# A change to a kernel

A Trainium2 kernel in raw Bass. Each change is traced through the code before it is run; then its result is given, and at the end why.

## The inputs

The reference program's inputs, by name, type and shape:

~~~text
L0_attn_x: float32 [4, 1024, 256]
L0_attn_w_qkv: float32 [768, 256]
L0_attn_w_out: float32 [256, 256]
L0_ffn_wqkv: float32 [2, 256, 1536]
L0_ffn_q_scale: float32 [2, 64]
L0_ffn_k_scale: float32 [2, 64]
L0_ffn_wo: float32 [2, 512, 256]
L0_ffn_ln_g: float32 [2, 256]
L0_ffn_ln_b: float32 [2, 256]
L0_ffn_w1: float32 [2, 256, 1364]
L0_ffn_b1: float32 [2, 1364]
L0_ffn_w2: float32 [2, 682, 256]
L0_ffn_b2: float32 [2, 256]
~~~

## The kernel

This version passes the check below. Parts that the changes do not touch are left out, as marked.

~~~python
from contextlib import ExitStack
import numpy as np
import concourse.bass as bass
from concourse import mybir
F32 = mybir.dt.float32
F32R = mybir.dt.float32r
ALU = mybir.AluOpType
ACT = mybir.ActivationFunctionType
AX_X = mybir.AxisListType.X
P = 128
B, L, D = 4, 1024, 256
KD = D // P
# ... lines 13 to 19 stand in the diff
def flat(ap):
    return ap.rearrange("o p n -> (o p) n")
def apart(eng, passed):
    eng.sem_inc(passed, 1)
def prepare_tokens(nc, wt, x, wqkv_t, rope, ident_in, xnt, qs_dram, ks_dram, v_dram, stored):
    with ExitStack() as ctx:
        sb = lambda n, s, d=F32: ctx.enter_context(nc.sbuf_tensor(n, s, d))
        ps = lambda n, s: ctx.enter_context(nc.psum_tensor(n, s, F32))
        sem = lambda n: ctx.enter_context(nc.semaphore(n))
        ident = sb("a_ident", [P, P])
        wqkv = sb("a_wqkv", [P, KD, 3 * D])
        table = sb("a_rope", [P, TILES, 2, G_DIM])
# ... lines 32 to 34 left out
        half = sb("half", [P, 4])
# ... lines 36 to 42 left out
        v_sb = sb("v_sb", [P, 2, 4, D])
# ... lines 44 to 47 left out
        dve_passed, pool_passed = sem("a_dve_passed"), sem("a_pool_passed")
# ... lines 49 to 68 left out
        with nc.Block() as block:
            @block.sync
            def _(sp):
                def load(i, c):
                    src = x[bass.ds(i, 1), c * CH:(c + 1) * CH, :].rearrange("o (t p) n -> p (o t) n", p=P)
                    sp.dma_start(x_in[:, c, :, :], src).then_inc(x_loaded[c], 16)
                def store(i, c):
                    sp.wait_ge(low_done, 8 * i + 4 * c + 4)
                    for part, dram in ((0, qs_dram), (1, ks_dram)):
                        for f in range(KD):
                            dst = dram[bass.ds(2 * i + f, 1), :, :, :, c * CH:(c + 1) * CH].rearrange("o h d s n -> (o h d) s n")
                            sp.dma_start(dst, split[:, c, 2 * part + f, :, :].bitcast(F32)).then_inc(stored[c], 16)
                    sp.wait_ge(v_copied, 8 * i + 4 * c + 4)
                    for f in range(KD):
                        dst = v_dram[bass.ds(2 * i + f, 1), c * 4:c * 4 + 4, :, :].rearrange("o t p n -> p (o t) n")
                        sp.dma_start(dst, v_sb[:, c, :, f * P:(f + 1) * P]).then_inc(stored[c], 16)
                load(0, 0)
# ... lines 86 to 88 left out
                load(0, 1)
                def load_next(i):
                    for c in range(2):
                        sp.wait_ge(xn_done, 8 * i + 4 * c + 4)
                        load(i + 1, c)
                load_next(0)
                with sp.Fori(0, B - 2) as i:
# ... lines 96 to 98 left out
                for i in (B - 2, B - 1):
# ... lines 100 to 102 left out
            def _(pool):
                nc.gpsimd.memset(half[:, :], -0.5).then_inc(half_set, 1)
                nc.gpsimd.memset(xnt[:, :, :, 0:1], 0.0).then_inc(half_set, 1)
                pool.wait_ge(half_set, 2)
                def inverse_deviation(i, c):
                    pool.wait_ge(moments_done, 8 * i + 4 * c + 4)
                    apart(pool, pool_passed)
                    nc.gpsimd.tensor_scalar(rstd[:, c, :], moments[:, c, :, 1], EPS, None, ALU.add).then_inc(eps_added, 1)
                    pool.wait_ge(eps_added, 2 * i + c + 1)
                    nc.gpsimd.tensor_tensor(rstd[:, c, :], rstd[:, c, :], half[:, :], ALU.pow).then_inc(rstd_done, 1)
                def body(i, last):
                    for c in range(2):
                        pool.wait_ge(xs_done, 4 * i + 2 * c + 2)
                        apart(pool, pool_passed)
                        for k in range(KD):
                            nc.gpsimd.tensor_copy(xnt[:, k, bass.ds(2 * i + c, 1), 1:].rearrange("p o n -> p (o n)"),
                                                  xs[:, c, k, :]).then_inc(xnt_done, 1)
                        if c == 0:
                            nc.gpsimd.tensor_copy(xnt[:, :, bass.ds(2 * i + 1, 1), 0:1].rearrange("p k o n -> p k (o n)"),
                                                  xs[:, 0, :, CH - 1:]).then_inc(xnt_done, 1)
                        for t in range(4 * c, 4 * c + 4):
# ... lines 124 to 126 left out
                            elif not isinstance(i, int) or i:
# ... lines 128 to 130 left out
                            if not last and t in (1, 4):
# ... lines 132 to 138 left out
                with pool.Fori(1, B - 1) as i:
                    body(i, False)
                body(B - 1, True)
            @block.vector
            def _(dve):
                def normalise(i, c):
# ... lines 145 to 148 left out
                    apart(dve, dve_passed)
# ... lines 150 to 158 left out
                def rotate(i, t, first):
# ... lines 160 to 162 left out
                    src = ps_qk[t % 2][:, :].rearrange("p (h n) -> p h n", n=G_DIM)
                    cos = table[:, t, 0, :].rearrange("p (o n) -> p o n", o=1).broadcast_to([P, 2 * G_HEADS, G_DIM])
                    sin = table[:, t, 1, :].rearrange("p (o n) -> p o n", o=1)
                    a = roped[:, t % 2, :].rearrange("p (h n) -> p h n", n=G_DIM)
                    r = turned[:, t % 2, :].rearrange("p (h n) -> p h n", n=G_DIM)
                    hd = G_DIM // 2
                    nc.vector.tensor_tensor(a, src, cos, ALU.mult)
                    nc.vector.tensor_tensor(r[:, :, 0:hd], src[:, :, hd:], sin[:, :, 0:hd].broadcast_to([P, 2 * G_HEADS, hd]), ALU.mult)
                    nc.vector.tensor_tensor(r[:, :, hd:], src[:, :, 0:hd], sin[:, :, hd:].broadcast_to([P, 2 * G_HEADS, hd]),
                                            ALU.mult).then_inc(rope_sin, 1)
                def low(i, t):
                    dve.wait_ge(high_done, 8 * i + t + 1)
                    c, s = t // 4, slice((t % 4) * P, (t % 4 + 1) * P)
                    nc.vector.tensor_tensor(split[:, c, :, 1, s], ps_t[t % 2][:, :].rearrange("p (f n) -> p f n", f=4),
                                            split[:, c, :, 0, s], ALU.subtract).then_inc(low_done, 1)
                def body(i, first, last):
                    for t in range(TILES):
# ... lines 180 to 184 left out
                        if not last and t in (1, 4):
                            normalise(i + 1, t // 4)
                        if not last and t in (3, 6):
                            scale(i + 1, t // 4, True)
                    if last:
# ... lines 190 to 196 left out
                with dve.Fori(1, B - 1) as i:
                    body(i, False, False)
                body(B - 1, False, True)
            @block.scalar
            def _(act):
# ... lines 202 to 208 left out
                def body(i, first, last):
                    if first:
                        take_x(i, 0, True)
                    for t in range(TILES):
                        c = t // 4
                        if t % 4 == 0 and not first:
                            act.wait_ge(stored[c], 16 * STORES * i)
# ... lines 216 to 219 left out
                        if t == TILES - 1 and not last:
# ... lines 221 to 225 left out
                with act.Fori(1, B - 1) as i:
                    body(i, False, False)
                body(B - 1, False, True)
            @block.tensor
            def _(pe):
                def turn_x(i, c, first):
# ... lines 232 to 234 left out
                    for k in range(KD):
                        for t in range(4):
                            mm = nc.tensor.transpose(ps_x[k][:, t * P:(t + 1) * P], xn[:, c, t, k * P:(k + 1) * P], ident[:, :])
                        mm.then_inc(x_turned, 1)
                def project(i, t, first):
                    c, s = t // 4, slice((t % 4) * P, (t % 4 + 1) * P)
# ... lines 241 to 245 left out
                    for k in range(KD):
                        mm = nc.tensor.matmul(ps_qk[t % 2][:, :], xs[:, c, k, s], wqkv[:, k, 0:2 * D], start=(k == 0), stop=(k == KD - 1))
                    mm.then_inc(qk_mm, 1)
                    for k in range(KD):
                        mm = nc.tensor.matmul(ps_v[t % 2][:, 0:D], xs[:, c, k, s], wqkv[:, k, 2 * D:], start=(k == 0), stop=(k == KD - 1))
                    mm.then_inc(v_mm, 1)
                def turn_qk(i, t, first):
# ... lines 253 to 255 left out
                    for f in range(4):
                        mm = nc.tensor.transpose(ps_t[t % 2][:, f * P:(f + 1) * P], qkr[:, t % 2, f * P:(f + 1) * P], ident[:, :])
                    mm.then_inc(qk_turned, 1)
                def body(i, first, last):
                    if first:
                        turn_x(i, 0, True)
                    for t in range(TILES):
# ... lines 263 to 265 left out
                        if t == TILES - 1 and not last:
# ... lines 267 to 271 left out
                    if last:
                        turn_qk(i, TILES - 1, False)
                pe.wait_ge(consts_in, 48)
                body(0, True, False)
                with pe.Fori(1, B - 1) as i:
                    body(i, False, False)
                body(B - 1, False, True)
def global_attention(nc, wt, ident_in, qs_dram, ks_dram, v_dram, stored, o_dram):
    with ExitStack() as ctx:
        sb = lambda n, s, d=F32: ctx.enter_context(nc.sbuf_tensor(n, s, d))
# ... lines 282 to 298 stand in the diff
        max_hl = sb("max_hl", [P, 2, 2, TILES], F32R)
        max_rows = sb("max_rows", [4 * TILES, P])
        ps_st = [ps(f"ps_st{j}", [P, L]) for j in range(2)]
        ps_m = [ps(f"ps_m{k}", [P, CH]) for k in range(3)]
        ps_o = ps("ps_o", [P, CH])
        pool_passed = sem("g_pool_passed")
        ident_loaded = sem("g_ident_loaded")
        v_ones = sem("v_ones")
        k_ones = sem("k_ones")
# ... lines 308 to 314 stand in the diff
        max_high = sem("max_high")
        split_done = sem("split_done")
        turned = sem("turned_maxima")
        rows_out = sem("rows_out")
        rows_in = [sem(f"rows_in{u}") for u in range(NB)]
        st_ready = sem("st_ready")
        exp_done = sem("exp_done")
        pv_done = sem("pv_done")
        o_copied = sem("o_copied")
        o_stored = [sem(f"o_stored{c}") for c in range(2)]
        HALF = 2 * TILES
        USES = 2 * HALF
        LEAD = USES + HALF
# ... lines 328 to 333 stand in the diff
            return ps_m[place(base, k) % M_BANKS]
        def before(base, k):
            return USES % M_BANKS if place(base, k) < USES % M_BANKS else M_BANKS
# ... lines 337 to 358 stand in the diff
                    dst = o_dram[bass.ds(NB * i + u, 1), :, :].rearrange("o p n -> (o p) n")
                    sp.dma_start(dst, o_sb[:, u % 2, :]).then_inc(o_stored[u % 2], 16)
                def body(i, first, last):
                    for u in range(NB):
                        if u:
                            store_o(i, u - 1)
                        elif not first:
                            store_o(i - 1, NB - 1)
                        if u < NB - 1:
                            place_rows(i, u + 1)
                        elif not last:
                            place_rows(i + 1, 0)
                        if not last:
                            if u == 0:
                                sp.wait_ge(v_placed, TILES * (i + 1))
                                load_v(i + 1)
                            sp.wait_ge(st_ready, 2 * TILES * (NB * i + u) + 2 * TILES)
                            load(i + 1, u)
                    if last:
# ... lines 378 to 390 stand in the diff
                place_rows(0, 0)
                wt.load_small(nc, sp)
                wt.load_wo(sp, 0)
                wt.load_w2(sp, 0)
                sp.wait_ge(wt.raw, 32)
                wt.load_wqkv(sp, 0)
                wt.load_w1(sp, 0)
                body(0, True, False)
                with sp.Fori(1, ITERS - 1) as i:
                    body(i, False, False)
                body(ITERS - 1, False, True)
                for c in range(2):
# ... lines 403 to 417 stand in the diff
                    pool.wait_ge(v_loaded, 16 * i + 16)
                    apart(pool, pool_passed)
                    nc.gpsimd.tensor_copy(v_st[:, kt, :, 1:1 + G_DIM], v_in[:, kt, :].rearrange("p (e n) -> p e n", n=G_DIM)).then_inc(v_placed, 1)
                def split_maxima(n):
                    pool.wait_ge(max_found, n + 1)
                    if not isinstance(n, int) or n:
                        pool.wait_ge(turned, n)
                    nc.gpsimd.tensor_tensor(max_hl[:, :, 0, :], row_max[:, :, :], zeros[:, :, :], ALU.add).then_inc(max_high, 1)
                    pool.wait_ge(max_high, n + 1)
                    nc.gpsimd.tensor_tensor(max_hl[:, :, 1, :], row_max[:, :, :], max_hl[:, :, 0, :], ALU.subtract).then_inc(split_done, 1)
                def body(i, last):
# ... lines 429 to 455 stand in the diff
                    place_v(0, kt)
                split_maxima(0)
                body(0, False)
                with pool.Fori(1, ITERS - 1) as i:
                    body(i, False)
                body(ITERS - 1, True)
            @block.tensor
            def _(pe):
# ... lines 464 to 497 stand in the diff
                        pe.wait_ge(o_copied, n)
                    for j in range(2):
                        for h in range(2):
                            r = 32 * (2 * j + h)
                            mm = nc.tensor.matmul(ps_o[r:r + 32, :], v_st[:, kt, 2 * u + j, :],
                                                  probs[:, kt % 4, j, h * CH:(h + 1) * CH], start=(kt == 0), stop=(kt == TILES - 1))
                    mm.then_inc(pv_done, 1)
                def body(i, first, last):
                    for u in range(NB):
                        n = NB * i + u
                        base = LEAD + USES * n
                        i1, u1 = (i, u + 1) if u + 1 < NB else (i + 1, 0)
                        i2, u2 = (i, u + 2) if u + 2 < NB else (i + 1, u + 2 - NB)
                        more1, more2 = not last or u + 1 < NB, not last or u + 2 < NB
# ... lines 512 to 532 stand in the diff
                                product(n, kt - 1, u)
                            elif u:
# ... lines 535 to 542 stand in the diff
                    half_maxima(0, HALF * half, 0, 0, half)
                pe.wait_ge(ident_loaded, 16)
                turn_maxima(-1, 0)
                half_maxima(0, USES, 0, 1, 0)
                body(0, True, False)
                with pe.Fori(1, ITERS - 1) as i:
                    body(i, False, False)
                body(ITERS - 1, False, True)
            @block.vector
            def _(dve):
# ... lines 553 to 559 stand in the diff
                    if not isinstance(n, int) or n:
                        dve.wait_ge(split_done, n)
                    nc.vector.tensor_reduce(row_max[:, :, :], maxima[:, par, :, :, :], AX_X, ALU.max).then_inc(max_found, 1)
                def body(i, last):
                    for u in range(NB):
                        n = NB * i + u
                        base = LEAD + USES * n
                        if not last or u + 1 < NB:
                            take_maxima(base, 0, (u + 1) % 2, 4, 4)
                        if not last or u + 2 < NB:
                            take_maxima(base, HALF, u % 2, 0)
                        if not last or u + 1 < NB:
# ... lines 572 to 589 stand in the diff
                body(ITERS - 1, True)
            @block.scalar
            def _(act):
                def take_rows(n, i, u):
                    act.wait_ge(turned, n + 1)
                    if u:
                        act.wait_ge(rows_in[u - 1], 32 * i + 32)
                    elif not isinstance(i, int) or i:
                        act.wait_ge(rows_in[NB - 1], 32 * i)
                    nc.scalar.copy(max_rows[:, :], ps_st[0][0:4 * TILES, 0:P]).then_inc(rows_out, 1)
                def copy_o(n, i, u):
                    act.wait_ge(pv_done, TILES * (n + 1))
                    if not isinstance(i, int) or 2 * i + u // 2:
                        act.wait_ge(o_stored[u % 2], 16 * (2 * i + u // 2))
                    nc.scalar.copy(o_sb[:, u % 2, :], ps_o[:, :]).then_inc(o_copied, 1)
                def body(i, first, last):
                    for u in range(NB):
                        n = NB * i + u
                        for kt in range(TILES):
                            for j in range(2):
                                act.wait_ge(st_ready, 2 * TILES * n + 2 * kt + j + 1)
                                if not isinstance(n, int) or TILES * n + kt >= 4:
                                    act.wait_ge(pv_done, TILES * n + kt - 3)
                                nc.scalar.activation(probs[:, kt % 4, j, :], ps_st[j][:, :], ACT.Exp,
                                                     scale=float(G_DIM) ** -0.5).then_inc(exp_done, 1)
                            if kt == TURN - 1 and (not last or u + 1 < NB):
                                take_rows(n + 1, i if u + 1 < NB else i + 1, (u + 1) % NB)
                            if kt == 0:
# ... lines 618 to 621 left out
                    if last:
                        copy_o(NB * i + NB - 1, i, NB - 1)
                for c in range(2):
                    act.wait_ge(stored[c], 16 * STORES * B)
# ... lines 626 to 631 left out
HEADS, HDIM = 8, 64
INNER = HEADS * HDIM
HID = int(D * 4 * 2 / 3)
CHUNKS = B * L // CH
WPC = CH // P
WINDOWS = CHUNKS * WPC
FT = HID // P
TAIL = HID - FT * P
TAIL_AT = 64
# ... lines 641 to 643 left out
class Weights:
    def __init__(self, ctx, nc, wqkv, wo, ln_g, ln_b, w1, b1, w2, b2, mask_in, ident_in):
        sb = lambda n, s, d=F32: ctx.enter_context(nc.sbuf_tensor(n, s, d))
        per = lambda n, s: [sb(f"{n}{l}", s) for l in range(DEPTH)]
        sem = lambda n: ctx.enter_context(nc.semaphore(n))
        self.dram = dict(wqkv=wqkv, wo=wo, ln_g=ln_g, ln_b=ln_b, w1=w1, b1=b1, w2=w2, b2=b2, mask=mask_in, ident=ident_in)
# ... lines 650 to 661 left out
        self.w1_dram = nc.dram_tensor("w1_raw", (DEPTH, D, 2 * HID), F32, kind="Internal").ap()
# ... lines 663 to 679 left out
    def copy_raw(self, sp):
        sp.dma_start(self.wqkv_dram, self.dram["wqkv"]).then_inc(self.raw, 16)
        sp.dma_start(self.w1_dram, self.dram["w1"]).then_inc(self.raw, 16)
    def load_wqkv(self, sp, l):
        sp.dma_start(self.wqkv[1][:, :, :].bitcast(F32), self.wqkv_dram[l].rearrange("(k p) n -> p k n", p=P)).then_inc(self.wqkv_in, 16)
    def load_wo(self, sp, l):
        sp.dma_start(self.wo[:, :, :], self.dram["wo"][l].rearrange("(k p) n -> p k n", p=P)).then_inc(self.wo_in, 16)
    def load_w1(self, sp, l):
        for k in range(KD):
            rows = self.w1_dram[l, k * P:(k + 1) * P, :]
            dst = self.w1[1][:, k, :].bitcast(F32)
            for to, start, n in ((0, HID, FT * P), (FT * P, 0, FT * P), (2 * FT * P, HID + FT * P, TAIL), (2 * FT * P + TAIL_AT, FT * P, TAIL)):
                sp.dma_start(dst[:, to:to + n], rows[:, start:start + n]).then_inc(self.w1_in, 16)
    def load_w2(self, sp, l):
        w2 = self.dram["w2"]
        sp.dma_start(self.w2[:, 0:FT, :], w2[l, 0:FT * P, :].rearrange("(k p) n -> p k n", p=P)).then_inc(self.w2_in, 16)
        sp.dma_start(self.w2[TAIL_AT:TAIL_AT + TAIL, FT, :], w2[l, FT * P:, :]).then_inc(self.w2_in, 16)
    def split_part(self, nc, pool, part):
        k, (w, loaded, count, high, low) = part % 2, ((self.wqkv, self.wqkv_in, 16, self.wqkv_high, self.wqkv_low),
                                                     (self.w1, self.w1_in, self.W1_LOADS, self.w1_high, self.w1_low))[part // 2]
        pool.wait_ge(loaded, count)
        nc.gpsimd.tensor_copy(w[0][:, k, :], w[1][:, k, :].bitcast(F32)).then_inc(high, 1)
        pool.wait_ge(high, k + 1)
        nc.gpsimd.tensor_tensor(w[1][:, k, :], w[1][:, k, :].bitcast(F32), w[0][:, k, :], ALU.subtract).then_inc(low, 1)
        pool.wait_ge(low, k + 1)
    def load_small(self, nc, sp):
        get = lambda dst, src: sp.dma_start(dst, src).then_inc(self.small_in, 16)
        b1, b2, ln_g, ln_b = (self.dram[n] for n in ("b1", "b2", "ln_g", "ln_b"))
        get(self.ident[:, :], self.dram["ident"])
        get(self.mask[:, 0:2, :], self.dram["mask"][0:2].rearrange("s p n -> p s n"))
        get(self.mask[:, 3, :], self.dram["mask"][2])
# ... lines 711 to 719 left out
def local_layers(nc, wt, xpos, q_scale, k_scale, xnt):
    with ExitStack() as ctx:
        sb = lambda n, s, d=F32: ctx.enter_context(nc.sbuf_tensor(n, s, d))
        ps = lambda n: ctx.enter_context(nc.psum_tensor(n, [P, CH], F32))
        sem = lambda n: ctx.enter_context(nc.semaphore(n))
# ... lines 725 to 737 left out
        probs = sb("l_probs", [P, HEADS, 2 * P])
# ... lines 739 to 753 left out
        dve_passed, pool_passed = sem("l_dve_passed"), sem("l_pool_passed")
# ... lines 755 to 773 left out
        exp_done = sem("l_exp_done")
# ... lines 775 to 790 left out
        PT, TQ, TK, SC = 0, 4, 5, 6
        def ring_use(W, r):
            return 5 * W - 7 + r // 2
        USES = (9, 8)
        WO, MEAN, GATE, W2 = 0, 1, 2, 7
        TAILS = 7
# ... lines 797 to 799 left out
        def run(eng, body, prepare=None):
            for g, la, lf, weights in PLAN:
                if weights and weights[0] == "wqkv" and prepare:
                    prepare(*weights)
                if isinstance(g, int):
# ... lines 805 to 809 left out
        def parts(g, w):
            if not isinstance(g, int):
# ... lines 812 to 818 left out
        with nc.Block() as block:
            @block.gpsimd
            def _(pool):
# ... lines 822 to 830 left out
                def body(g, la, lf, before_hidden=None):
                    for w in range(WPC):
# ... lines 833 to 836 left out
                        apart(pool, pool_passed)
# ... lines 838 to 844 left out
                        if not isinstance(g, int) or W:
                            pool.wait_ge(ring_ready[TK % 2], ring_use(W, TK) + 1)
                        nc.gpsimd.tensor_tensor(qk_n[:, :, :].rearrange("p s (h n) -> p (s h) n", n=HDIM),
                                                rope_a[:, :, :].rearrange("p s (h n) -> p (s h) n", n=HDIM),
                                                inv_norm[:, :].unsqueeze(2).broadcast_to([P, 2 * HEADS, HDIM]),
# ... lines 850 to 852 left out
            def _(pe):
                def project(g, w, la):
# ... lines 855 to 857 left out
                    for n, (bank, done, free) in enumerate(((ps_q, q_mm, roped), (ps_k, k_mm, roped), (ps_v, v_mm, v_out))):
                        if not isinstance(g, int) or W:
                            pe.wait_ge(free, W)
                        for e, (k, a, b) in enumerate(THREE):
                            mm = nc.tensor.matmul(bank[:, :], h[a][:, k, w * P:(w + 1) * P], wt.wqkv[b][:, k, n * INNER:(n + 1) * INNER],
                                                  start=(e == 0), stop=(e == len(THREE) - 1))
                        mm.then_inc(done, 1)
                def ring_wait(W, r):
                    if not isinstance(W, int) or ring_use(W, r) > 0:
                        pe.wait_ge(ring_taken[r % 2], ring_use(W, r))
                def turn_probs(W, p):
                    pe.wait_ge(p_ready, 4 * (W - 2) + p + 1)
                    ring_wait(W, PT + p)
                    for j in range(2):
                        for s in range(2):
                            mm = nc.tensor.transpose(ring[(PT + p) % 2][:, (2 * j + s) * P:(2 * j + s + 1) * P],
                                                     probs[:, 2 * p + j, s * P:(s + 1) * P], wt.ident[:, :])
                    mm.then_inc(ring_ready[(PT + p) % 2], 1)
                def values(W, w, p):
                    ws = (w - 2) % WPC
                    pe.wait_ge(ring_taken[(PT + p) % 2], ring_use(W, PT + p) + 1)
                    if p == 0 and (not isinstance(W, int) or W > 2):
                        pe.wait_ge(o_out, W - 2)
                    for s, slot in enumerate(((ws - 1) % WPC, ws)):
                        for j in range(2):
                            head = 2 * p + j
                            mm = nc.tensor.matmul(ps_o[j * HDIM:(j + 1) * HDIM, p * P:(p + 1) * P],
                                                  v_ring[:, slot, head * HDIM:(head + 1) * HDIM], p_turned[:, p % 2, j, s, :],
                                                  start=(s == 0), stop=(s == 1))
                    if p == HEADS // 2 - 1:
                        mm.then_inc(pv_mm, 1)
                def turn_qk(W, s):
# ... lines 890 to 892 left out
                    for p in range(HEADS // 2):
                        mm = nc.tensor.transpose(ring[r % 2][:, p * P:(p + 1) * P], qk_n[:, s, p * P:(p + 1) * P], wt.ident[:, :])
                    mm.then_inc(ring_ready[r % 2], 1)
                def scores(W, w):
                    ws = (w - 1) % WPC
                    pe.wait_ge(ring_taken[TQ % 2], ring_use(W, TQ) + 1)
                    pe.wait_ge(ring_taken[TK % 2], ring_use(W, TK) + 1)
                    for p in range(HEADS // 2):
                        r = SC + p
                        ring_wait(W, r)
                        for j in range(2):
                            out = ring[r % 2][:, 2 * j * P:(2 * j + 2) * P]
                            if ws:
                                mm = nc.tensor.matmul(out, q_pad[j][:, p, :], k_ring[:, p, (ws - 1) * P:(ws + 1) * P], start=True, stop=True)
                            else:
                                nc.tensor.matmul(out[:, 0:P], q_pad[j][:, p, :], k_ring[:, p, (WPC - 1) * P:], start=True, stop=True)
                                mm = nc.tensor.matmul(out[:, P:], q_pad[j][:, p, :], k_ring[:, p, 0:P], start=True, stop=True)
                        mm.then_inc(ring_ready[r % 2], 1)
                def ffn_fill(g, bank, use, operands):
                    if not isinstance(g, int) or (g - 2) * USES[bank] + use > 0:
                        pe.wait_ge(ffn_taken[bank], (g - 2) * USES[bank] + use)
                    for n, (a, b) in enumerate(operands):
                        mm = nc.tensor.matmul(ffn[bank][:, :], a, b, start=(n == 0), stop=(n == len(operands) - 1))
                    mm.then_inc(ffn_ready[bank], 1)
                def output_product(g, lf):
                    pe.wait_ge(o_out, WPC * (g - 1))
                    for m in range(KD):
                        ffn_fill(g, m, WO, [(wt.wo[:, p, m * P:(m + 1) * P], o_ring[:, bass.ds(g % 2, 1), p, :].rearrange("p o n -> p (o n)"))
                                            for p in range(HEADS // 2)])
                def shifted(src):
                    return src[:, 0, 1:], src[:, 1, 0:CH]
# ... lines 924 to 930 left out
                def hidden_tile(g, lf, f):
                    if f == 0:
                        pe.wait_ge(normed, KD * (g - 1))
                    for bank in range(2):
# ... lines 935 to 1003 left out
            def _(sp):
                load_tables = lambda l: sp.dma_start(tables[l][:, :, :, :], xpos.rearrange("(t p) s n -> p t s n", p=P)).then_inc(tables_in[l], 16)
                load_tables(0)
                for s, scale in enumerate((q_scale, k_scale)):
                    sp.dma_start(scales[:, :, s, :], scale.unsqueeze(0).broadcast_to([P, DEPTH, HDIM])).then_inc(scales_in, 16)
# ... lines 1009 to 1020 left out
            def _(act):
                def head_squares(W):
                    for s, (bank, mm) in enumerate(((ps_q, q_mm), (ps_k, k_mm))):
                        act.wait_ge(mm, W + 1)
                        if not isinstance(W, int) or W:
                            act.wait_ge(added, W)
                        nc.scalar.activation(rope_b[:, s, :], bank[:, :], ACT.Square).then_inc(squared, 1)
# ... lines 1028 to 1046 left out
                def exponentials(W):
                    for head in range(HEADS):
# ... lines 1049 to 1051 left out
                        nc.scalar.activation(probs[:, head, :], probs[:, head, :], ACT.Exp, bias=neg_max[:, head:head + 1], scale=-1.0,
                                             accum_out=total[:, head:head + 1]).then_inc(exp_done, 1)
# ... lines 1054 to 1123 left out
            def _(dve):
                def take_h(g, n):
                    if not isinstance(g, int) or g:
                        dve.wait_ge(v_mm, WPC * g)
                    src = lambda k, s: xnt[:, k, bass.ds(n, 1), s].rearrange("p o n -> p (o n)")
                    cols = (slice(1, 1 + CH), slice(0, CH))
                    for k in range(KD):
                        nc.vector.tensor_copy(h[0][:, k, :], src(k, cols[k])).then_inc(h_high, 1)
                    for k in range(KD):
                        dve.wait_ge(h_high, KD * g + k + 1)
                        nc.vector.tensor_tensor(h[1][:, k, :], src(k, cols[k]), h[0][:, k, :], ALU.subtract).then_inc(h_ready, 1)
# ... lines 1135 to 1153 left out
                def mask_and_max(g, w, pairs):
# ... lines 1155 to 1160 left out
                    for head in range(2 * pairs.start, 2 * pairs.stop):
# ... lines 1162 to 1165 left out
                        src = ring[r % 2][:, (head % 2) * 2 * P:(head % 2 + 1) * 2 * P]
# ... lines 1167 to 1169 left out
                def normalise(W):
                    dve.wait_ge(exp_done, HEADS * W)
                    nc.vector.reciprocal(inv_total[:, :], total[:, :]).then_inc(inv_total_done, 1)
                    dve.wait_ge(inv_total_done, W)
                    for p in range(HEADS // 2):
                        for j in range(2):
                            head = 2 * p + j
# ... lines 1177 to 1180 left out
                def add_attention(g, n):
                    nc.vector.tensor_scalar(mid[:, :, 0:1], mid[:, :, CH:CH + 1], wt.parity[:, bass.ds(g % 2, 1)], None, ALU.mult).then_inc(carried, 1)
# ... lines 1183 to 1208 left out
                def hidden_tile(g, lf, f):
# ... lines 1210 to 1213 left out
                    rows, bank, use = (slice(0, P), 1, GATE + f) if f < FT else (slice(TAIL_AT, TAIL_AT + TAIL), 0, TAILS)
                    dve.wait_ge(ffn_ready[bank], (g - 2) * USES[bank] + use + 1)
                    nc.vector.scalar_tensor_tensor(out=hidden[rows, f, :], in0=ffn[bank][rows, :], scalar=wt.b1[lf][rows, 0, f:f + 1],
                                                   in1=gate[rows, f % 2, :], op0=ALU.add, op1=ALU.mult).then_inc(ffn_taken[bank], 1)
# ... lines 1218 to 1221 left out
                def carry(g, n):
                    for m in range(KD):
                        dve.wait_ge(ffn_taken[1 - m], (g - 2) * USES[1 - m] + W2 + m + 1)
                    nc.vector.tensor_scalar(xnt[:, :, bass.ds((n + 1) % CHUNKS, 1), 0:1].rearrange("p k o n -> p k (o n)"),
                                            xnt[:, :, bass.ds(n, 1), CH:CH + 1].rearrange("p k o n -> p k (o n)"),
                                            wt.parity[:, bass.ds((g + 1) % 2, 1)], None, ALU.mult).then_inc(x_out, 1)
                def body(g, la, lf, before_hidden=None):
                    n = g - 2 - CHUNKS * lf if lf is not None else None
                    for w in range(WPC):
# ... lines 1231 to 1233 left out
                        if w == 0 and (not isinstance(g, int) or g < LAST):
                            nc.vector.tensor_copy(wt.mask[:, 2:3, :], wt.mask[:, bass.ds(g % 2, 1), :]).then_inc(mask_picked, 1)
# ... lines 1236 to 1282 left out
                def scale_tables(l):
                    half = HDIM // 2
# ... lines 1285 to 1297 left out
def combine(nc, x, w_out_t, ident_in, spread_in, xnt, o_dram, out):
    with ExitStack() as ctx:
        sb = lambda n, s: ctx.enter_context(nc.sbuf_tensor(n, s, F32))
        ps = lambda n: ctx.enter_context(nc.psum_tensor(n, [P, CH], F32))
        sem = lambda n: ctx.enter_context(nc.semaphore(n))
# ... lines 1303 to 1331 left out
        with nc.Block() as block:
            @block.sync
            def _(sp):
                def load_sums(b):
                    src = o_dram.rearrange("(b u) (s r) n -> b (u s) r n", b=B, r=2 * G_DIM)[bass.ds(b, 1), :, 0, :].rearrange("o g n -> (o g) n")
                    sp.dma_start(sums[:, :], src).then_inc(sums_in, 16)
                def load_o(b, c):
                    for f in range(KD):
                        src = o_dram.rearrange("(i u) (j h r) n -> i h (u j) r n", u=4, j=2, h=2)
                        src = src[bass.ds(2 * b + f, 1), c, :, 1:1 + G_DIM, :].rearrange("o g r n -> (o g) r n")
                        sp.dma_start(o_in[:, c, f, :], src).then_inc(chunk_in[c], 16)
                def load_x(b, c):
                    src = x[bass.ds(b, 1), c * CH:(c + 1) * CH, :].rearrange("o (t p) n -> p (o t) n", p=P)
                    sp.dma_start(x_in[:, c, :, :], src).then_inc(x_arrived[c], 16)
                def store(b, c):
                    sp.wait_ge(summed, 4 * b + 2 * c + 2)
                    dst = out[bass.ds(b, 1), c * CH:(c + 1) * CH, :].rearrange("o (t p) n -> p (o t) n", p=P)
                    sp.dma_start(dst, result[:, c, :, :]).then_inc(out_stored[c], 16)
# ... lines 1350 to 1369 left out
                for c in range(2):
                    sp.wait_ge(out_stored[c], 16 * B)
# ... lines 1372 to 1380 left out
            def _(dve):
# ... lines 1382 to 1386 left out
                def invert(b):
                    dve.wait_ge(sums_in, 16 * (b + 1))
                    nc.vector.reciprocal(inv_sums[0:SUMS, bass.ds(b % 2, 1), :].rearrange("p o n -> p (o n)"), sums[:, :]).then_inc(inverted, 1)
# ... lines 1390 to 1421 left out
            def _(pe):
# ... lines 1423 to 1429 left out
                def project(b, c, first):
# ... lines 1431 to 1433 left out
                    for m in range(KD):
                        for f in range(KD):
                            mm = nc.tensor.matmul(ps_s[m][:, :], w_out[:, f, m * P:(m + 1) * P], o_n[:, c, f, :], start=(f == 0), stop=(f == KD - 1))
                        mm.then_inc(s_ready, 1)
                def turn(b, c, first):
# ... lines 1439 to 1441 left out
                    for m in range(2):
                        for t in range(2):
                            for k in range(KD):
                                s = slice((2 * m + t) * P, (2 * m + t + 1) * P)
                                mm = nc.tensor.transpose(ps_t[c][m][:, t * D + k * P:t * D + (k + 1) * P], gated[:, c, k, s], ident[:, :])
                        mm.then_inc(turned_back, 1)
# ... lines 1448 to 1461 left out
def rope_table():
    half = G_DIM // 2
# ... lines 1464 to 1467 left out
def xpos_table():
# ... lines 1469 to 1471 left out
    base = (idx.astype(np.float64) + 0.4 * HDIM) / (1.4 * HDIM)
# ... lines 1473 to 1484 left out
def gated_attention_kernel(nc, x, w_qkv_t, w_out_t, wqkv, q_scale, k_scale, wo, ln_g, ln_b, w1, b1, w2, b2,
                           rope, xpos, masks, ident, spread, out):
    with ExitStack() as ctx:
        internal = lambda n, s: nc.dram_tensor(n, s, F32, kind="Internal").ap()
        xnt = ctx.enter_context(nc.sbuf_tensor("xnt", [P, KD, CHUNKS, 1 + CH], F32))
        qs_dram = internal("qs", (2 * B, 8, G_DIM, 2, L))
        ks_dram = internal("ks", (2 * B, 8, G_DIM, 2, L))
        v_dram = internal("v", (2 * B, TILES, P, P))
        o_dram = internal("o", (UNITS, P, CH))
        stored = [ctx.enter_context(nc.semaphore(f"stored{c}")) for c in range(2)]
# ... lines 1495 to 1524 left out
~~~

## The check

Each version is built for the chip and then run in the instruction-level simulator with its race detector on. The run must end, and the outputs must be finite and agree with the reference within bounds. A version can fail by a data race, a semaphore race, a deadlock, NaN or inf, wrong values, a read of memory that it has not written, or a refusal by the build. The simulator fills memory that was never written with NaN and refuses most reads of bytes that still belong to an earlier tile.

## Change 1, to the kernel above

~~~diff
--- before.py
+++ after.py
@@ -13,7 +13,6 @@
 TILES = L // P
 G_HEADS, G_DIM = 16, 16
 UNITS = B * G_HEADS // 2
-SPLIT = 4 * G_DIM
 CH = 512
 EPS = 1e-5
 STORES = 2 * KD + KD
@@ -282,17 +281,13 @@
         ps = lambda n, s: ctx.enter_context(nc.psum_tensor(n, s, F32))
         sem = lambda n: ctx.enter_context(nc.semaphore(n))
         NB = 4
-        ROWS = SPLIT + 2
-        PADDED = 96
+        BLOCK, PAIRS, TERMS, ROWS = 4 * G_DIM, 2 * G_DIM, 3 * G_DIM, 3 * G_DIM + 2
         ident = sb("g_ident", [P, P])
-        stacks = lambda u: [[sb(f"{n}_st{u}{j}", [PADDED, L], F32R) for j in range(2)] for n in "qk"]
-        first_stacks = [stacks(u) for u in range(2)]
+        q_st, k_st = zip(*[[sb(f"{n}_st{u}", [2 * BLOCK, L], F32R) for n in "qk"] for u in range(NB)])
         v_st = sb("v_st", [P, TILES, 2 * NB, 2 * G_DIM])
         v_in = sb("v_in", [P, TILES, P])
         probs = sb("probs", [P, 4, 2, L])
         o_sb = sb("o_sb", [P, 2, CH])
-        last_stacks = stacks(NB - 1)
-        q_st, k_st = zip(*(first_stacks + [stacks(u) for u in range(2, NB - 1)] + [last_stacks]))
         maxima = sb("maxima", [P, 2, 2, TILES, 2])
         row_max = sb("row_max", [P, 2, TILES])
         zeros = sb("zeros", [P, 2, TILES])
@@ -308,7 +303,6 @@
         qk_in = [sem(f"qk_in{u}") for u in range(NB)]
         v_loaded = sem("v_loaded")
         v_placed = sem("v_placed")
-        rows_zeroed = sem("rows_zeroed")
         m_ready = sem("m_ready")
         m_used = sem("m_used")
         max_found = sem("max_found")
@@ -328,6 +322,11 @@
         M_BANKS = 3
         TURN = 6
         ITERS = UNITS // NB
+        LOADS = 16 * 8
+        def side(e):
+            return 1 - e // 2 % 2
+        def rows(j, n):
+            return slice(BLOCK * j, BLOCK * j + n)
         def place(base, k):
             return (base + HALF + k) % USES if isinstance(base, int) else k
         def bank(base, k):
@@ -337,22 +336,25 @@
         with nc.Block() as block:
             @block.sync
             def _(sp):
-                def load(i, u):
+                def load(i, u, first=False):
                     for j in range(2):
-                        head = 2 * u + j
+                        head, at = 2 * u + j, BLOCK * j
                         src = qs_dram[bass.ds(i, 1), head, :, :, :].rearrange("o d s n -> (o d s) n")
-                        sp.dma_start(q_st[u][j][0:SPLIT, :].bitcast(F32),
-                                     src.unsqueeze(0).broadcast_to([2, 2 * G_DIM, L])).then_inc(qk_in[u], 16)
-                        for s in range(2):
-                            src = ks_dram[bass.ds(i, 1), head, :, s, :].rearrange("o d n -> (o d) n")
-                            sp.dma_start(k_st[u][j][2 * s * G_DIM:2 * (s + 1) * G_DIM, :].bitcast(F32),
-                                         src.unsqueeze(1).broadcast_to([G_DIM, 2, L])).then_inc(qk_in[u], 16)
+                        sp.dma_start(q_st[u][at:at + PAIRS, :].bitcast(F32), src).then_inc(qk_in[u], 16)
+                        src = ks_dram[bass.ds(i, 1), head, :, 0, :].rearrange("o d n -> (o d) n")
+                        sp.dma_start(k_st[u][at:at + PAIRS, :].bitcast(F32),
+                                     src.unsqueeze(1).broadcast_to([G_DIM, 2, L])).then_inc(qk_in[u], 16)
+                        if first:
+                            sp.wait_ge(k_ones, 2 * u + j + 1)
+                        for dst, dram, s in ((q_st, qs_dram, 0), (k_st, ks_dram, 1)):
+                            src = dram[bass.ds(i, 1), head, :, s, :].rearrange("o d n -> (o d) n")
+                            sp.dma_start(dst[u][at + PAIRS:at + TERMS, :].bitcast(F32), src).then_inc(qk_in[u], 16)
                 def load_v(i):
                     sp.dma_start(v_in[:, :, :], v_dram[bass.ds(i, 1), :, :, :].rearrange("o t p n -> p (o t) n")).then_inc(v_loaded, 16)
                 def place_rows(i, u):
                     sp.wait_ge(rows_out, NB * i + u + 1)
                     for j in range(2):
-                        sp.dma_start(q_st[u][j][SPLIT:ROWS, :].bitcast(F32),
+                        sp.dma_start(q_st[u][BLOCK * j + TERMS:BLOCK * j + ROWS, :].bitcast(F32),
                                      max_rows[j * 2 * TILES:(j + 1) * 2 * TILES, :]).then_inc(rows_in[u], 16)
                 def store_o(i, u):
                     sp.wait_ge(o_copied, NB * i + u + 1)
@@ -378,13 +380,12 @@
                         store_o(i, NB - 1)
                 for c in range(2):
                     sp.wait_ge(stored[c], 16 * STORES * (B - 1))
-                for u in range(NB - 1):
-                    load(0, u)
+                for u in range(NB):
+                    load(0, u, True)
                     if u == 0:
                         sp.dma_start(ident[:, :], ident_in).then_inc(ident_loaded, 16)
                 for c in range(2):
                     sp.wait_ge(stored[c], 16 * STORES * B)
-                load(0, NB - 1)
                 load_v(0)
                 sp.wait_ge(wt.set, wt.SETS)
                 wt.copy_raw(sp)
@@ -403,15 +404,6 @@
                     sp.wait_ge(o_stored[c], UNITS // 2 * 16)
             @block.gpsimd
             def _(pool):
-                def zero_rows(u, end):
-                    for j in range(2):
-                        nc.gpsimd.memset(q_st[u][j][SPLIT:end, :].bitcast(F32), 0.0).then_inc(rows_zeroed, 1)
-                for u in range(NB):
-                    if u == NB - 1:
-                        for c in range(2):
-                            pool.wait_ge(stored[c], 16 * STORES * B)
-                    zero_rows(u, PADDED)
-                pool.wait_ge(rows_zeroed, 2 * NB)
                 for cols in (slice(0, 1), slice(1 + G_DIM, 2 * G_DIM)):
                     nc.gpsimd.memset(v_st[:, :, :, cols], 1.0).then_inc(v_ones, 1)
                 def place_v(i, kt):
@@ -429,27 +421,16 @@
                     for u in range(NB):
                         n = NB * i + u
                         if not last or u + 1 < NB:
-                            pool.wait_ge(rows_zeroed, 2 * UNITS if last else 2 * (NB + n))
                             pool.wait_ge(v_placed, TILES * (i + 1))
                             split_maxima(n + 1)
                         if not last:
+                            pool.wait_ge(split_done, n + 2)
+                            if isinstance(i, int):
+                                wt.split_part(nc, pool, u)
                             if u == NB - 1:
-                                for kt in range(TILES - 1):
+                                for kt in range(TILES):
                                     pool.wait_ge(pv_done, TILES * n + kt + 1)
                                     place_v(i + 1, kt)
-                            pool.wait_ge(st_ready, 2 * TILES * n + 2 * TILES)
-                            pool.wait_ge(split_done, n + 2)
-                            if u == NB - 1:
-                                pool.wait_ge(v_placed, TILES * (i + 2) - 1)
-                            apart(pool, pool_passed)
-                            zero_rows(u, ROWS)
-                            if isinstance(i, int):
-                                pool.wait_ge(rows_zeroed, 2 * (NB + n + 1))
-                                wt.split_part(nc, pool, u)
-                            if u == NB - 1:
-                                pool.wait_ge(pv_done, TILES * n + TILES)
-                                pool.wait_ge(rows_zeroed, 2 * (NB + n + 1))
-                                place_v(i + 1, TILES - 1)
                 nc.gpsimd.memset(zeros[:, :, :], 0.0).then_inc(v_ones, 1)
                 pool.wait_ge(v_ones, 3)
                 for kt in range(TILES):
@@ -464,34 +445,36 @@
                 def maxima_scores(base, use, u, qt, j, h):
                     if not isinstance(base, int) or base + use >= M_BANKS:
                         pe.wait_ge(m_used, base + use + 1 - before(base, use))
-                    nc.tensor.matmul(bank(base, use)[:, :], q_st[u][j][:, qt * P:(qt + 1) * P],
-                                     k_st[u][j][:, h * CH:(h + 1) * CH], start=True, stop=True).then_inc(m_ready, 1)
+                    r = rows(j, TERMS)
+                    nc.tensor.matmul(bank(base, use)[:, :], q_st[u][r, qt * P:(qt + 1) * P],
+                                     k_st[u][r, h * CH:(h + 1) * CH], start=True, stop=True).then_inc(m_ready, 1)
                 def operands_in(i, u):
                     if isinstance(i, int) and i == 0:
                         pe.wait_ge(k_ones, 2 * (u + 1))
-                    pe.wait_ge(qk_in[u], 96 * i + 96)
-                    pe.wait_ge(rows_zeroed, 2 * (NB * i + u) + 2)
+                    pe.wait_ge(qk_in[u], LOADS * i + LOADS)
                 def half_maxima(base, k, i, u, half):
                     if half == 0:
                         operands_in(i, u)
                     for n in range(HALF):
-                        maxima_scores(base, k + n, u, 4 * half + n // 4, n // 2 % 2, n % 2)
+                        maxima_scores(base, k + n, u, 4 * half + n // 4, side(n), n % 2)
                 def turn_maxima(n, kt):
                     pe.wait_ge(split_done, n + 2)
                     if not isinstance(n, int) or n >= 0:
                         pe.wait_ge(exp_done, 2 * TILES * n + 2 * kt - 1)
                     nc.tensor.transpose(ps_st[0][0:4 * TILES, 0:P], max_hl[:, :, :, :].rearrange("p a b c -> p (a b c)").bitcast(F32),
                                         ident[:, :]).then_inc(turned, 1)
-                def scores(n, kt, u, j, more):
+                def scores(n, kt, u, j, h, more):
                     g = 2 * TILES * n + 2 * kt + j
-                    if not isinstance(n, int) or g >= 2:
-                        pe.wait_ge(exp_done, g - 1)
-                    if kt == TURN and j == 0 and more:
-                        pe.wait_ge(rows_out, n + 2)
-                    for h in range(2):
-                        mm = nc.tensor.matmul(ps_st[j][:, h * CH:(h + 1) * CH], k_st[u][j][:, kt * P:(kt + 1) * P],
-                                              q_st[u][j][:, h * CH:(h + 1) * CH], start=True, stop=True)
-                    mm.then_inc(st_ready, 1)
+                    if h == 0:
+                        if not isinstance(n, int) or g >= 2:
+                            pe.wait_ge(exp_done, g - 1)
+                        if kt == TURN and j == 0 and more:
+                            pe.wait_ge(rows_out, n + 2)
+                    r = rows(j, ROWS)
+                    mm = nc.tensor.matmul(ps_st[j][:, h * CH:(h + 1) * CH], k_st[u][r, kt * P:(kt + 1) * P],
+                                          q_st[u][r, h * CH:(h + 1) * CH], start=True, stop=True)
+                    if h == 1:
+                        mm.then_inc(st_ready, 1)
                 def product(n, kt, u):
                     pe.wait_ge(exp_done, 2 * TILES * n + 2 * kt + 2)
                     if kt == 0 and (not isinstance(n, int) or n):
@@ -512,21 +495,25 @@
                         pe.wait_ge(rows_in[u], 32 * i + 32)
                         for kt in range(TILES):
                             if kt < 4:
-                                m = [(4 * kt + e, u1, 4 + kt, e // 2, e % 2) for e in range(4)] if more1 else []
+                                m = [(4 * kt + e, u1, 4 + kt, side(e), e % 2) for e in range(4)] if more1 else []
                             else:
-                                m = [(HALF + 4 * (kt - 4) + e, u2, kt - 4, e // 2, e % 2) for e in range(4)] if more2 else []
+                                m = [(HALF + 4 * (kt - 4) + e, u2, kt - 4, side(e), e % 2) for e in range(4)] if more2 else []
                                 if kt == 4 and more2:
                                     operands_in(i2, u2)
                             if kt == TURN and more1:
                                 turn_maxima(n, kt)
-                            early = 2 if kt == TURN else 1
                             for j in range(2):
-                                for e in (range(early) if j == 0 else range(early, 2)):
-                                    if m:
-                                        maxima_scores(base, *m[e])
-                                scores(n, kt, u, j, more1)
-                            if m:
-                                maxima_scores(base, *m[2])
+                                for h in range(2):
+                                    e = 2 * j + h
+                                    if kt == TURN and j == 0:
+                                        if m and h == 0:
+                                            maxima_scores(base, *m[0])
+                                            maxima_scores(base, *m[1])
+                                        scores(n, kt, u, j, h, more1)
+                                    else:
+                                        scores(n, kt, u, j, h, more1)
+                                        if m:
+                                            maxima_scores(base, *m[e])
                             if u == (1 if kt == 0 else 0):
                                 pe.wait_ge(v_placed, TILES * i + (kt - 1) % TILES + 1)
                             if kt:
@@ -535,8 +522,6 @@
                                 product(n - 1, TILES - 1, u - 1)
                             elif not first:
                                 product(n - 1, TILES - 1, NB - 1)
-                            if m:
-                                maxima_scores(base, *m[3])
                         if last and u == NB - 1:
                             product(n, TILES - 1, u)
                 for half in range(2):
@@ -553,7 +538,7 @@
                 def take_maxima(base, k, par, tile, count=1):
                     for e in range(4 * count):
                         dve.wait_ge(m_ready, base + k + e + 1)
-                        nc.vector.tensor_reduce(maxima[:, par, e // 2 % 2, tile + e // 4, e % 2:e % 2 + 1], bank(base, k + e)[:, :],
+                        nc.vector.tensor_reduce(maxima[:, par, side(e), tile + e // 4, e % 2:e % 2 + 1], bank(base, k + e)[:, :],
                                                 AX_X, ALU.max).then_inc(m_used, 1)
                 def join_maxima(n, par, uses):
                     dve.wait_ge(m_used, uses)
@@ -572,18 +557,12 @@
                             join_maxima(n + 1, (u + 1) % 2, base + HALF)
                         if not last or u + 2 < NB:
                             take_maxima(base, HALF + 4, u % 2, 1, 3)
-                def set_ones(u):
+                for u in range(NB):
                     for j in range(2):
-                        nc.vector.memset(k_st[u][j][SPLIT:PADDED, :].bitcast(F32), -1.0).then_inc(k_ones, 1)
-                set_ones(0)
-                set_ones(1)
+                        nc.vector.memset(k_st[u][BLOCK * j + PAIRS:BLOCK * (j + 1), :].bitcast(F32), -1.0).then_inc(k_ones, 1)
                 take_maxima(0, 0, 0, 0, 8)
                 join_maxima(0, 0, USES)
                 take_maxima(0, USES, 1, 0, 4)
-                for c in range(2):
-                    dve.wait_ge(stored[c], 16 * STORES * B)
-                set_ones(2)
-                set_ones(3)
                 body(0, False)
                 with dve.Fori(1, ITERS - 1) as i:
                     body(i, False)
~~~

### Trace

1. Hunks in order.
- `SPLIT` goes.
- Sixteen `[96, L]` stacks become eight `[128, L]` tensors `q_st[u]`, `k_st[u]`. `last_stacks`, which stood after `o_sb`, is removed.
- `rows_zeroed` is removed; `LOADS`, `side` and `rows` are new.
- `load` issues other DMAs, and with `first` waits on `k_ones`. `place_rows` writes new partitions.
- All four units load before the wait for `stored` at `16 * STORES * B`.
- Pool loses `zero_rows` and its `stored` wait, and `body` is reordered.
- PE uses row slices, alternates sides and splits `scores` by h.
- DVE indexes by `side`, sets ones for all units at once, and loses its `stored` wait.

2. Are the operand rows right? With BLOCK 64, PAIRS 32, TERMS 48 and ROWS 50, block j starts at partition 64j. Rows 0-31 pair q (d, s) with k high repeated, rows 32-47 pair q high with k low, and rows 48-49 pair the maximum's high and low parts with -1. The low·low product is dropped, which is a second-order term. `maxima_scores` reads 48 rows, so the maximum rows need no zeros. The matmul row starts 0 and 64 are legal tile positions.

3. Is anything read unwritten? The memset covers block rows 32-63 of k, at partitions 32-63 and 96-127. SP waits `k_ones` at `2 * u + j + 1` before overwriting rows 32-47; for u=3, j=1 that is 8, and DVE makes 8 increments with no wait before them. PE waits `k_ones` at `2 * (u + 1)`. Rows 48-49 of q come from `place_rows`, guarded by `rows_in[u]`. All bytes read have a writer.

4. Does `LOADS` agree? Each j has one q DMA, one k DMA and two term DMAs: 4, so 8 per unit, or 128. PE waits 128 for i=0, 256 for i=1 and 128·ITERS for the last i. The reload waits `st_ready` for the unit's last scores, after the earlier maxima reads in PE order. `place_rows(i + 1, 0)` writes rows 48-49 of q_st[0], while the maxima reads take rows 0-47. These are disjoint.

5. Do PE and DVE agree on sides? PE gives uses 0,1 to j=1 and uses 2,3 to j=0; `take_maxima` stores at `side(e)` with the same e. At kt=0 the order is s(0,0), m0, s(0,1), m1, s(1,0), m2, s(1,1), m3. At kt=6, m0 and m1 precede both j=0 scores, and e=2,3 follow j=1's. Use numbers stay ascending.

6. Can row tiles 0 and 64 meet in one PSUM bank? Scores write the four banks of `ps_st`, each bank with one j; `turn_maxima` also writes the first, with a full-row transpose. Maxima rotate over `ps_m`, and each refill waits `m_used`, so the previous matmul there has been read. `ps_o` is fed by full-row products. PSUM totals 4+3+1 = 8 banks. The Trainium skill's PSUM page warns of two row tiles writing one bank at once; this order avoids that.

7. Does any wait loop close? At kt=6 `turn_maxima` needs `split_done` n+2. That needs uses 0-19 (kt 0-4) and `join_maxima(n + 1)`, whose `split_done` n+1 came one unit earlier. m0 and m1 then need DVE to drain uses 16-22, and DVE is past the join. ACT's `take_rows` needs `turned`, and only afterwards does PE wait `rows_out`. Pool's `place_v(i + 1, 7)` waits on the product that PE issues at kt=0 of the next unit, where PE has no `v_placed` wait with u=0. No cycle appears.

8. What do the removed `stored` waits leave open? The previous phase's stores are DMAs out of `split` and `v_sb`. SP now waits only `16 * STORES * (B - 1)` before loading, so the last batch's stores may be in flight. The surviving waits for the full count, on SP before `load_v(0)` and on ACT, show that entering this phase does not await those DMAs. The question becomes which bytes are written early.

9. Addresses from the common base, per partition. New phase: ident 0.5 KiB, stacks 8·4 = 32, v_st 8, v_in 4, probs 32, o_sb 4. The sum is 80.5 KiB, where `maxima` (256 B), `row_max` (64), `zeros` (64), `max_hl` (128) and `max_rows` (512) now start. The first 32 KiB of stacks coincide with the old `first_stacks`, which were also written before the full `stored` count. The new stack writes also reach partitions 96-127, but the stores read all 128 partitions, so a clash there would already have shown on the lower ones. The five small tensors, however, moved down 32 KiB, to where `last_stacks` began.

10. What lay at 80.5 KiB before? Printed: a_ident 0.5, a_wqkv 6, a_rope 1. From indexing: x_in 8, xn 8, xs 8, roped 4, turned 4, qkr 4, split 2·4·2·512·4 = 32, about 0.3 for statistics, then v_sb 8. If those left-out tensors precede `v_sb`, it spans about 75.8 to 83.8 KiB, and its c=1 half about 79.8 to 83.8. Their declarations are left out, so this is an estimate. The passing code supports it: loads, zeros and ones of `last_stacks`, exactly at 80.5, all waited for `stored` at the full count, while `load(0, 2)` at 96.5 did not.

11. Who writes there early? Pool issues the two `v_st` memsets and then `nc.gpsimd.memset(zeros[:, :, :], 0.0)`, with no wait before it. The `pool.wait_ge(stored[c], 16 * STORES * B)` that preceded it has gone. DVE's `take_maxima(0, 0, 0, 0, 8)` writes `maxima` later, after `m_ready`, which descends from `load(0, 0)` and the B-1 count. The last `sp.dma_start(dst, v_sb[:, c, :, f * P:(f + 1) * P])` for c=1 reads those bytes and signals only `stored[1]`. Its being issued earlier is not completion; per the Trainium skill's DMA page, only the full semaphore count is. Nothing printed orders that read before the memset.

12. Does the damage precede other faults? Numerics, counts and PSUM closed. An early write over `v_sb` could alter stored v only under unlucky timing, whereas the detector reports the missing order itself. The forecast is a data race between Pool's `zeros` memset (or DVE's `maxima` writes) and the final `v_sb` store. The remaining doubt is the left-out allocations that fix `v_sb`'s address.

Verdict before the run: it fails with a data race (chance of passing: 30 in 100).

### Result

The version read memory that it had not written, or went out of bounds.

~~~text
RuntimeError: Attempt to read data for sbuf tensor v_sb (id: 37) accessed memory that's potentially conflicting with
  - zeros (line 280, 
~~~

## Trying a fix

Step 11 names this fault. The message pairs `v_sb` (id 37), still read by its last stores, with `zeros`, allocated through the `sb` lambda at line 280; it is cut there. Pool needs its wait back, and `maxima`, moved down alongside `zeros`, gets one on DVE.

~~~diff
--- before.py
+++ after.py
@@ -405,4 +405,6 @@
             @block.gpsimd
             def _(pool):
+                for c in range(2):
+                    pool.wait_ge(stored[c], 16 * STORES * B)
                 for cols in (slice(0, 1), slice(1 + G_DIM, 2 * G_DIM)):
                     nc.gpsimd.memset(v_st[:, :, :, cols], 1.0).then_inc(v_ones, 1)
@@ -561,4 +563,6 @@
                     for j in range(2):
                         nc.vector.memset(k_st[u][BLOCK * j + PAIRS:BLOCK * (j + 1), :].bitcast(F32), -1.0).then_inc(k_ones, 1)
+                for c in range(2):
+                    dve.wait_ge(stored[c], 16 * STORES * B)
                 take_maxima(0, 0, 0, 0, 8)
                 join_maxima(0, 0, USES)
~~~

Every early Pool write and every DVE write to `maxima` or `row_max` now follows both full `stored` counts. Those counts come from DMAs already issued, and DVE signals all eight `k_ones` before waiting, so SP cannot deadlock. The early stack loads stay within the first 32.5 KiB, as before. No space or count changes. A second fault in the reordered PE or Pool bodies, hidden by this early stop, remains the main risk. Chance of passing: 80 in 100.

The patched version passed the check.

The patched version passed in the simulator; it was not run on a chip. The waits cure the conflict but hold Pool's first memsets until the stores finish. The DVE wait was not tested alone, and its need is not shown. The forecast's "within the first 32.5 KiB, as before" is wrong: the old early `load(0, 2)` reached 96.5 to 112.5 KiB.

## Why change 1 failed

The stated check decides the kind of failure: most reads are refused once a later tensor has written their bytes. Before the change, the small tensors stood at 112.5 KiB, and the writers of `last_stacks` at 80.5 KiB awaited the full `stored` count. The change moved the small tensors to 80.5 KiB and removed the wait that stood before Pool's `zeros` memset. A chip is exposed too: by the Trainium skill's DMA page, only the full semaphore count shows that a DMA has finished, so the memset could corrupt v.

The trace in hindsight. Steps 8 to 11 reached the named pair. Step 12 chose the wrong kind of failure: "the detector reports the missing order itself". It did not weigh the check's other rule, that the simulator "refuses most reads of bytes that still belong to an earlier tile", which can stop a run first.

Step 12 also left the damage to "unlucky timing". Pool reaches the `zeros` memset with no wait after the two `v_st` memsets, so the early write needs no unlucky timing: in the run, a read of `v_sb` met bytes that `zeros` held. Step 11's other candidate, DVE's `maxima` writes, comes only after loads and matmuls, which made Pool's memset the better first suspect.

The sizes in step 9, the `LOADS` count in step 4 and the order of uses in steps 5 and 7 hold. The address of `v_sb` in step 10 remains an estimate, since its neighbours' declarations are left out.

To carry over. When a change drops, resizes or reorders SBUF tensors, or removes a completion wait, while an earlier phase's DMAs may still be using SBUF, recompute the addresses of every tensor written before the completion wait. An overlap between tensors of two phases can be refused as an ownership conflict before any race is reported.
